# A change to a kernel

A Trainium2 kernel in raw Bass. Each change is traced through the code before it is run; then its result is given, and at the end why.

## The inputs

The reference program's inputs, by name, type and shape:

~~~text
x: float32 [4, 512, 256]
ctx_1024: float32 [4, 512, 256]
fside_BxSxS2_0: float32 [4, 512, 512]
mask_BxS2_ik0: int32 [4, 512]
g_xattn: float32 [2]
g_ffn: float32 [2]
L0_xattn_WQ_w: float32 [256, 256]
L0_xattn_WQ_b: float32 [256]
L0_xattn_WK_w: float32 [256, 256]
L0_xattn_WK_b: float32 [256]
L0_xattn_WV_w: float32 [256, 256]
L0_xattn_WV_b: float32 [256]
L0_xattn_WO_w: float32 [256, 256]
L0_xattn_WO_b: float32 [256]
L0_ffn_w_q: float32 [256, 512]
L0_ffn_w_k: float32 [256, 512]
L0_ffn_w_gate: float32 [256, 64]
L0_ffn_value_experts: float32 [8, 8, 256, 64]
L0_ffn_output_experts: float32 [8, 8, 64, 256]
L1_xattn_ln_gamma: float32 [256]
L1_xattn_ln_beta: float32 [256]
L1_xattn_w_q: float32 [256, 1024]
L1_xattn_w_kv: float32 [256, 2048]
L1_xattn_w_out: float32 [1024, 256]
L1_xattn_b_out: float32 [256]
L1_xattn_gate: float32 [1]
L1_ffn_w_q: float32 [2048, 256]
L1_ffn_keys: float32 [8, 64, 2, 128]
L1_ffn_expert_down: float32 [4096, 256]
L1_ffn_expert_up: float32 [4096, 256]
L1_ffn_norm_w: float32 [256]
~~~

## The kernel

This version passes the check below. Parts that the changes do not touch are left out, as marked.

~~~python
from contextlib import ExitStack
import numpy as np
import concourse.bass as bass
from concourse import mybir
F32 = mybir.dt.float32
BF16 = mybir.dt.bfloat16
I32 = mybir.dt.int32
U32 = mybir.dt.uint32
ALU = mybir.AluOpType
ACT = mybir.ActivationFunctionType
AX = mybir.AxisListType
P = 128
B, S, D = 4, 512, 256
QT = S // P
# ... lines 15 to 20 left out
        self.sem = ctx.enter_context(nc.semaphore(name))
# ... lines 22 to 32 left out
class Attention:
# ... lines 34 to 49 left out
        g, qt, j, _ = self.unit(u)
# ... lines 51 to 53 left out
    def keys(self, qt):
        return qt + 1 if self.causal else QT
# ... lines 56 to 63 left out
EHI, ELO = 128, 32
def build(nc, a, out):
    with ExitStack() as ctx:
        def sb(name, shape, dt=F32):
            return ctx.enter_context(nc.sbuf_tensor(name, shape, dt))
        def sem(name):
            return ctx.enter_context(nc.semaphore(name))
        banks = ctx.enter_context(nc.psum_tensor("banks", [P, 8, 512], F32))
# ... lines 72 to 75 left out
        m["ident"] = sb("ident", [P, P])
# ... lines 77 to 79 left out
        m["big1"] = sb("big1", [P, 8192])
# ... lines 81 to 83 left out
        m["work"] = sb("work", [P, 18800])
# ... lines 85 to 93 left out
    at = [0]
    region = m[key]
    def take(*shape):
        n = int(np.prod(shape))
        v = region[:, at[0]:at[0] + n]
        at[0] += n
        if len(shape) == 2:
            v = v.rearrange("p (a b) -> p a b", b=shape[1])
        elif len(shape) == 3:
            v = v.rearrange("p (a b c) -> p a b c", b=shape[1], c=shape[2])
        return v
# ... lines 105 to 141 left out
    def __init__(self, nc, ctx, m, name, take, second=None, tiles=QT, xstage=None, staged_used=None):
# ... lines 143 to 213 left out
def c_attention(nc, a, m):
    A = C_
    s, v = m["s"], weight_views(m)
    banks, ident, x = m["banks"], m["ident"], m["x"]
    SB = [banks[:, 2 * i:2 * i + 2, :] for i in range(2)]
    TB = [banks[:, 4 + i, :] for i in range(2)]
# ... lines 220 to 222 left out
    take = carve(m)
    DK, T, PAIR = A.dk, A.tiles, 2
    NS, ON = 4, 12
    STEPS = T * QT
    ctxT, vtok = c_context(m), carve(m, "wc")(QT, A.width)
    pT = carve(m, "big2")(2 * PAIR * QT, S)
    xstage, xnT = take(QT, D), [take(KC, S) for _ in range(2)]
    qT, kT = take(2, S), take(2, S)
    prob = take(NS * PAIR, S)
    onorm = take(ON, S)
    y, bo = take(2, D), take(D)
    low, rowsum, rinv = take(NS, PAIR), take(NS, PAIR), take(NS, PAIR)
    CW, HALF = 512, P // 2
    with ExitStack() as ctx:
# ... lines 237 to 243 left out
        p_ready, rinv_ready, normed = sig("probs_ready", 2 * STEPS), sig("rinv_ready", STEPS), sig("probs_normalised", STEPS)
        t_made = sig("probs_transposed", 2 * STEPS)
        pt0_ready, pt1_ready = sig("pT_first_ready", STEPS), sig("pT_second_ready", STEPS)
        av_made, on_ready = sig("av_made", T), sig("onorm_ready", T)
# ... lines 248 to 256 left out
        with nc.Block() as block:
# ... lines 258 to 265 left out
            def _(eng):
                def turn_x(b, c):
                    eng.wait_ge(norm.done.sem, norm.done.at(b, QT))
                    if b == 0 and c == 0:
                        bank = FB[0]
                    else:
                        bank = FB[1]
                    if b > 0:
                        eng.wait_ge(q_ready.sem, q_ready.at(b - 1, T - 1 + c))
                    for t in range(QT):
                        last = eng.transpose(bank[:, t * P:(t + 1) * P], xstage[:, t, c * P:(c + 1) * P], ident[:, :])
                    last.then_inc(xt_made.sem, 1)
                def keys(b, t):
# ... lines 279 to 290 left out
                def queries(b, t):
# ... lines 292 to 304 left out
                def values(b, c, kt, bank):
                    for kc in range(KC):
                        last = eng.matmul(bank, ctxT[:, kc, b * S + kt * P:b * S + (kt + 1) * P],
                                          wv[:, kc, c * CW:(c + 1) * CW], start=(kc == 0), stop=(kc == KC - 1))
                    last.then_inc(v_made.sem, 1)
# ... lines 310 to 410 left out
            def _(eng):
                def spread_probs(n, j):
# ... lines 413 to 417 left out
                    eng.activation(prob[:, n % NS * PAIR + j, :], SB[n % 2][:, j, :], ACT.Exp,
                                   bias=low[:, n % NS, j:j + 1], accum_out=rowsum[:, n % NS, j:j + 1]
# ... lines 420 to 427 left out
                def take_values(b, c, kt, bank):
                    eng.wait_ge(v_made.sem, v_made.at(b, c * QT + kt + 1))
                    if c == 1:
                        if b:
                            eng.wait_ge(av_made.sem, av_made.at(b - 1, T))
                    elif b:
                        eng.wait_ge(av_made.sem, av_made.at(b - 1, T // 2))
                    eng.activation(vtok[:, kt, c * CW:(c + 1) * CW], bank, ACT.Copy).then_inc(v_ready.sem, 1)
# ... lines 436 to 469 left out
            def _(eng):
                def take_x(b, c):
                    eng.wait_ge(xt_made.sem, xt_made.at(b, c + 1))
                    if b >= 2:
                        eng.wait_ge(q_made.sem, q_made.at(b - 2, T))
                    eng.tensor_scalar(xnT[b % 2][:, c, :], FB[0] if b == 0 and c == 0 else FB[1], m["cols"][:, 4 + c:5 + c],
                                      m["cols"][:, 6 + c:7 + c], ALU.mult, ALU.add).then_inc(xt_ready.sem, 1)
                def take_keys(b, t):
                    eng.wait_ge(k_made.sem, k_made.at(b, t + 1))
                    if b or t >= 2:
                        eng.wait_ge(s_made.sem, s_made.at(b, (t - 1) * QT))
                    eng.tensor_copy(kT[:, t % 2, :], FB[0]).then_inc(k_ready.sem, 1)
                def take_queries(b, t):
                    eng.wait_ge(q_made.sem, q_made.at(b, t + 1))
                    if b or t >= 2:
                        eng.wait_ge(s_made.sem, s_made.at(b, (t - 1) * QT))
                    eng.tensor_scalar(qT[:, t % 2, :], FB[1], DK ** -0.5, None, ALU.mult).then_inc(q_ready.sem, 1)
                def lowest(n):
                    eng.wait_ge(s_made.sem, s_made.at(0, n + 1))
                    if n >= NS:
                        eng.wait_ge(p_ready.sem, p_ready.at(0, 2 * (n - NS + 1)))
                    eng.tensor_reduce(low[:, n % NS, :], SB[n % 2], AX.X, ALU.max, negate=True).then_inc(low_ready.sem, 1)
                def normalise(n):
                    eng.wait_ge(p_ready.sem, p_ready.at(0, 2 * n + 2))
                    eng.reciprocal(rinv[:, n % NS, :], rowsum[:, n % NS, :]).then_inc(rinv_ready.sem, 1)
                    eng.wait_ge(rinv_ready.sem, rinv_ready.at(0, n + 1))
                    for j in range(PAIR):
                        one = prob[:, n % NS * PAIR + j, :]
                        last = eng.tensor_scalar(one, one, rinv[:, n % NS, j:j + 1], None, ALU.mult)
                    last.then_inc(normed.sem, 1)
# ... lines 500 to 546 left out
def b_attention(nc, a, m):
    A = B_
    s, v = m["s"], weight_views(m)
    banks, ident, x = m["banks"], m["ident"], m["x"]
    SB, TB = [banks[:, i, :] for i in range(2)], [banks[:, 2 + i, :] for i in range(2)]
# ... lines 552 to 555 left out
    take, wide, spare = carve(m), carve(m, "wc"), carve(m, "wab")
    DK, T, PAIR = A.dk, A.tiles, 2
    HALF = P // 2
    NS, NG = 3, 3
    STEPS, VU, GE = T * QT, QT * HB, A.groups * EB
# ... lines 561 to 567 left out
    prob, pT = take(NS * PAIR, S), take(PAIR, QT, S)
    scaled, spread = take(NG, EB * DK), take(NG, S)
    low, rowsum, rinv = take(NS, PAIR), take(NS, PAIR), take(NS, PAIR)
# ... lines 571 to 576 left out
    with ExitStack() as ctx:
# ... lines 578 to 587 left out
        p_ready, rinv_ready, normed = sig("probs_ready", STEPS), sig("rinv_ready", STEPS), sig("probs_gated", STEPS)
        t_made, pt0_ready, pt1_ready = sig("probs_transposed", STEPS), sig("pT_first_ready", STEPS), sig("pT_second_ready", STEPS)
        av_made, ot_ready = sig("av_made", T), sig("onT_ready", T)
# ... lines 591 to 598 left out
        with nc.Block() as block:
# ... lines 600 to 623 left out
            def _(eng):
                def turn_x(b, c):
                    eng.wait_ge(norm.done.sem, norm.done.at(b, QT))
                    if c == 1 and b:
                        eng.wait_ge(ot_ready.sem, ot_ready.at(b - 1, T - 1))
                    elif c == 1:
                        eng.wait_ge(xt_ready.sem, xt_ready.at(b, 1))
                    elif b:
                        eng.wait_ge(q_ready.sem, q_ready.at(b - 1, T))
                    for t in range(QT):
                        last = eng.transpose(FB[:, t * P:(t + 1) * P], xstage[:, t, c * P:(c + 1) * P], ident[:, :])
                    last.then_inc(xt_made.sem, 1)
# ... lines 636 to 642 left out
                def keys(b, t):
# ... lines 644 to 655 left out
                def queries(b, t):
                    if t >= 2:
                        eng.wait_ge(ot_ready.sem, ot_ready.at(b, t - 1))
                    else:
                        eng.wait_ge(k_ready.sem, k_ready.at(b, t + 1))
                    for kc in range(KC):
                        last = eng.matmul(FB, wq[:, kc, t * P:(t + 1) * P], xnT[:, kc, :],
                                          start=(kc == 0), stop=(kc == KC - 1))
                    last.then_inc(q_made.sem, 1)
# ... lines 665 to 671 left out
                def values(b, units):
# ... lines 673 to 803 left out
            def _(eng):
                def take_x(b, c):
                    eng.wait_ge(xt_made.sem, xt_made.at(b, c + 1))
                    if b:
                        eng.wait_ge(q_made.sem, q_made.at(b - 1, T))
                    eng.activation(xnT[:, c, :], FB, ACT.Copy).then_inc(xt_ready.sem, 1)
# ... lines 810 to 815 left out
                def take_keys(b, t):
                    eng.wait_ge(k_made.sem, k_made.at(b, t + 1))
                    if b or t >= 2:
                        eng.wait_ge(s_made.sem, s_made.at(b, (t - 1) * QT))
                    eng.activation(kT[:, t % 2, :], FB, ACT.Copy).then_inc(k_ready.sem, 1)
                def take_queries(b, t):
                    eng.wait_ge(q_made.sem, q_made.at(b, t + 1))
                    if b or t >= 2:
                        eng.wait_ge(s_made.sem, s_made.at(b, (t - 1) * QT))
                    eng.activation(qT[:, t % 2, :], FB, ACT.Copy, scale=-(DK ** -0.5)).then_inc(q_ready.sem, 1)
                def take_hits(b):
# ... lines 827 to 829 left out
                    eng.activation(hitT[b % 2][0:HB * EB, :], FB[0:HB * EB, :], ACT.Copy).then_inc(hit_ready.sem, 1)
                def spread_probs(qt, n):
                    L = P * (qt + 1)
                    eng.wait_ge(low_ready.sem, low_ready.at(0, n + 1))
                    if n >= NS:
                        eng.wait_ge(rinv_ready.sem, rinv_ready.at(0, n - NS + 1))
                    for j in range(PAIR):
                        one = prob[:, n % NS * PAIR + j, 0:L]
                        last = eng.activation(one, one, ACT.Exp, bias=low[:, n % NS, j:j + 1], scale=-1.0,
                                              accum_out=rowsum[:, n % NS, j:j + 1])
                    last.then_inc(p_ready.sem, 1)
                def take_probs(qt, n):
                    eng.wait_ge(t_made.sem, t_made.at(0, n + 1))
                    if n >= QT:
                        eng.wait_ge(av_made.sem, av_made.at(0, n // QT))
# ... lines 845 to 847 left out
                def take_out(b, t):
                    eng.wait_ge(av_made.sem, av_made.at(b, t + 1))
                    if b >= 2:
                        eng.wait_ge(sp_ready.sem, sp_ready.at(b - 2, GE))
                    eng.activation(onT[b % 2][:, t, :], FB, ACT.Copy).then_inc(ot_ready.sem, 1)
# ... lines 853 to 886 left out
            def _(eng):
# ... lines 888 to 907 left out
                def values(b):
                    for n in range(VU + 1):
# ... lines 910 to 921 left out
                        if w >= 0:
                            h, t = VALUES[w]
                            eng.wait_ge(val_scaled.sem, val_scaled.at(b, w + 1))
                            if w == 0 and b:
                                eng.wait_ge(av_made.sem, av_made.at(b - 1, T))
# ... lines 927 to 929 left out
                def lowest(qt, n):
                    L = P * (qt + 1)
                    eng.wait_ge(s_made.sem, s_made.at(0, n + 1))
                    if n >= NS:
                        eng.wait_ge(t_made.sem, t_made.at(0, n - NS + 1))
                        eng.wait_ge(p_ready.sem, p_ready.at(0, n - NS + 1))
                    for j in range(PAIR):
                        last = eng.tensor_tensor_reduce(prob[:, n % NS * PAIR + j, 0:L], SB[j][:, 0:L], cneg[:, S - L:S],
                                                        1.0, 3.0e38, ALU.add, ALU.min, low[:, n % NS, j:j + 1])
                    last.then_inc(low_ready.sem, 1)
                def gate_probs(b, t, qt, n):
                    L = P * (qt + 1)
                    eng.wait_ge(p_ready.sem, p_ready.at(0, n + 1))
                    eng.reciprocal(rinv[:, n % NS, :], rowsum[:, n % NS, :]).then_inc(rinv_ready.sem, 1)
                    eng.wait_ge(rinv_ready.sem, rinv_ready.at(0, n + 1))
                    for j in range(PAIR):
                        one, h = prob[:, n % NS * PAIR + j, 0:L], t * PAIR + j
# ... lines 947 to 949 left out
                def take_probs(qt, n):
                    eng.wait_ge(t_made.sem, t_made.at(0, n + 1))
                    if n >= QT:
                        eng.wait_ge(av_made.sem, av_made.at(0, n // QT))
# ... lines 954 to 1003 left out
def a_attention(nc, a, m):
    A = A_
    s, v = m["s"], weight_views(m)
    banks, ident, x = m["banks"], m["ident"], m["x"]
    SB, TB = [banks[:, j, :] for j in range(4)], banks[:, 4:6, :]
    OB, MB = banks[:, 6, :], banks[:, 7, :]
    wq, wk, wv, wo, bo = (v["A." + w] for w in ("wq", "wk", "wv", "wo", "bo"))
    gate = m["gates"][:, 0:1]
    take, big1, big2, wide = carve(m), carve(m, "big1"), carve(m, "big2"), carve(m, "wc")
    GH, DK, G, STRIP, HALF = A.group, A.dk, A.groups, A.strip, P // 2
    PER = G * QT
    LAST = B * PER
    ctxT, braw = big2(KC, B * S), big2(QT, S)
    vtok = [big1(QT, A.heads, STRIP) for _ in range(2)]
    onorm, whole = big1(2, S), [big1(KC, S) for _ in range(2)]
    pT = [wide(GH, QT, 2 * P) for _ in range(2)]
    prob = take(2, GH, S)
    qs, ks = take(G, S), take(G, S)
    qc, kc_ = take(2, S), take(2, S)
    oT = take(S)
    rows = [take(2, S) for _ in range(2)]
# ... lines 1025 to 1064 stand in the diff
    TOOK = {}
    for on_act in (True, False):
        for n, job in enumerate(job for job in JOBS if (job[0] in ON_ACT) == on_act):
            TOOK[job] = n + 1
    with ExitStack() as ctx:
        def sem(name):
            return ctx.enter_context(nc.semaphore("A_" + name))
        cols_loaded, wk_loaded, wq_loaded, wv_loaded = sem("cols_loaded"), sem("wk_loaded"), sem("wq_loaded"), sem("wv_loaded")
        wo_loaded, shift_step, shifted = sem("wo_loaded"), sem("shift_step"), sem("x_shifted")
        compacted = [sem(f"compacted_{g}") for g in range(G)]
        ctx_first, ctx_rest = sem("ctx_first_loaded"), sem("ctx_rest_loaded")
        mask_loaded, bias_loaded = sem("mask_loaded"), [sem(f"bias_loaded_{t}") for t in range(QT)]
        stat_step, root_step, newton_step, staged = sem("stat_step"), sem("root_step"), sem("newton_step"), sem("xn_staged")
        row_step, fold_step, fold_first = sem("row_step"), sem("fold_step"), sem("fold_first_step")
        ones_made = sem("ones_made")
        job_made, act_took, dve_took = sem("job_made"), sem("act_took"), sem("dve_took")
# ... lines 1081 to 1087 stand in the diff
            return (act_took if job[0] in ON_ACT else dve_took), TOOK[job]
        def bank_free(eng, job):
            sem_, count = took(JOBS[MADE[job] - 2])
            eng.wait_ge(sem_, count)
# ... lines 1092 to 1094 left out
        def fold_rows(eng, b):
# ... lines 1096 to 1098 left out
            if b >= 2:
                eng.wait_ge(dve_took, TOOK[("k", b - 2, 1)])
# ... lines 1101 to 1103 left out
            eng.tensor_scalar(mm, mraw, 0.0, None, ALU.is_equal).then_inc(row_step, 1)
            eng.tensor_scalar(mzero, mcraw, 0.0, None, ALU.is_equal).then_inc(row_step, 1)
            eng.wait_ge(row_step, n + 2)
            eng.tensor_scalar(rows[b % 2][:, 0, :], mm, -1.0, 1.0, ALU.mult, ALU.add).then_inc(row_step, 1)
            eng.tensor_scalar(rows[b % 2][:, 1, :], mm, scale, -scale, ALU.mult, ALU.add).then_inc(row_step, 1)
            eng.tensor_scalar(mcol, mzero, -1.0, 1.0, ALU.mult, ALU.add).then_inc(row_step, 1)
        def fold_bias(eng, b, t, done, n, keep, scratch):
# ... lines 1111 to 1114 left out
            if b >= 2:
                eng.wait_ge(low_ready, GH * PER * (b - 1))
# ... lines 1117 to 1123 left out
        with nc.Block() as block:
            @block.sync
            def _(eng):
                tokens = a["x"].rearrange("b (t p) d -> p (b t) d", p=P)
                context = a["ctxT"].rearrange("(c p) n -> p c n", p=P)
                def load_mask(b):
                    if b:
                        eng.wait_ge(row_step, ROWS * b)
                    eng.dma_start(mraw, a["mask"][b].rearrange("(a k) -> a k", a=1).to_broadcast([P, S])).then_inc(mask_loaded, 16)
                    eng.dma_start(mcraw, a["mask.cols"][b]).then_inc(mask_loaded, 16)
# ... lines 1134 to 1136 left out
                def move(whole, spread, job, b, t):
                    eng.wait_ge(dve_took, TOOK[job])
                    if b:
                        eng.wait_ge(s_made, PER * (b - 1) + 2 * QT * (t + 1))
# ... lines 1141 to 1146 left out
                def compact(b, g):
                    eng.wait_ge(dve_took, TOOK[("mult", G * b + g)])
                    if b >= 2:
                        eng.wait_ge(job_made, MADE[("out", b - 2, QT - 1)])
# ... lines 1151 to 1159 left out
                eng.dma_start(ctxT[:, :, 0:S], context[:, :, 0:S]).then_inc(ctx_first, 16)
# ... lines 1161 to 1167 left out
                eng.dma_start(ctxT[:, :, S:], context[:, :, S:]).then_inc(ctx_rest, 16)
# ... lines 1169 to 1175 left out
                for b in range(B):
# ... lines 1177 to 1185 left out
                    if b:
                        compact(b - 1, G - 1)
# ... lines 1188 to 1196 left out
                compact(B - 1, G - 1)
            @block.gpsimd
            def _(eng):
                def stage_x(b):
                    eng.wait_ge(newton_step, 4 * (b + 1))
                    eng.wait_ge(s["x_loaded"], 16)
                    eng.wait_ge(job_made, MADE[("x", b - 1, 1)])
# ... lines 1204 to 1207 left out
                def shift_x(b):
                    if b == 0:
                        eng.wait_ge(shift_step, 2)
                        eng.wait_ge(staged, QT)
                    else:
                        eng.wait_ge(staged, QT + b)
                    for t in range(QT):
                        xt = x[:, b * QT + t, :]
                        eng.tensor_tensor(xt, xt, shift, ALU.add).then_inc(shifted, 1)
                eng.memset(ident[:, :], 0.0).then_inc(s["identity_made"], 1)
                eng.wait_ge(s["identity_made"], 1)
                eng.affine_select(out=ident[:, :], in_=ident[:, :], compare_op=ALU.not_equal, fill=1.0,
                                  base=0, pattern=[[-1, P]], channel_multiplier=1).then_inc(s["identity_made"], 1)
                for i in range(2):
                    eng.memset(vtok[i][:, :, :, DK:STRIP], 1.0).then_inc(ones_made, 1)
                fold_rows(eng, 0)
# ... lines 1224 to 1232 stand in the diff
                    if b + 1 < B:
                        fold_rows(eng, b + 1)
            @block.tensor
            def _(eng):
                def keys_first():
                    eng.wait_ge(wk_loaded, 16)
                    eng.wait_ge(ctx_first, 16)
                    for kc in range(KC):
                        for j in range(GH):
                            last = eng.matmul(SB[0][STRIP * j:STRIP * (j + 1), :], wk[:, kc, DK * j:DK * j + STRIP],
                                              ctxT[:, kc, 0:S], start=(kc == 0), stop=(kc == KC - 1))
                    last.then_inc(job_made, 1)
                def queries_first():
                    eng.wait_ge(wq_loaded, 16)
                    eng.wait_ge(act_took, TOOK[("x", 0, 1)])
                    for kc in range(KC):
                        for j in range(GH):
                            last = eng.matmul(SB[3][STRIP * j:STRIP * (j + 1), :], wq[:, kc, DK * j:DK * j + STRIP],
                                              xnT[:, kc, :], start=(kc == 0), stop=(kc == KC - 1))
                    last.then_inc(job_made, 1)
                def turn_x(b, c, bank):
                    eng.wait_ge(staged, QT if b == 0 else QT + b)
                    if b:
                        eng.wait_ge(job_made, MADE[("q", b - 1, 1)])
                        bank_free(eng, ("x", b, c))
                    for t in range(QT):
                        last = eng.transpose(bank[:, t * P:(t + 1) * P], xstage[:, t, c * P:(c + 1) * P], ident[:, :])
                    last.then_inc(job_made, 1)
                def queries(b, t, bank):
                    if bank is MB and b + t:
                        bank_free(eng, ("q", b, t))
                    eng.wait_ge(act_took, TOOK[("x", b, 1)])
                    for kc in range(KC):
                        last = eng.matmul(bank, wq[:, kc, t * P:(t + 1) * P], xnT[:, kc, :],
                                          start=(kc == 0), stop=(kc == KC - 1))
                    last.then_inc(job_made, 1)
                def keys(b, t, bank):
                    if bank is MB:
                        bank_free(eng, ("k", b, t))
                    if b:
                        eng.wait_ge(ctx_rest, 16)
                    for kc in range(KC):
                        last = eng.matmul(bank, wk[:, kc, t * P:(t + 1) * P], ctxT[:, kc, b * S:(b + 1) * S],
                                          start=(kc == 0), stop=(kc == KC - 1))
                    last.then_inc(job_made, 1)
                def values(b, c, bank):
                    if bank is MB:
                        bank_free(eng, ("v", b, c))
                    else:
                        eng.wait_ge(wv_loaded, 16)
                    for i in range(2):
                        at = b * S + (2 * c + i) * P
# ... lines 1285 to 1287 left out
                    last.then_inc(job_made, 1)
                def constant():
                    bank_free(eng, ("const",))
                    eng.wait_ge(cols_loaded, 16)
                    eng.wait_ge(wo_loaded, 32)
                    for kc in range(KC):
# ... lines 1294 to 1308 stand in the diff
                            last = eng.matmul(MB[STRIP * j:STRIP * (j + 1), qt * P:(qt + 1) * P],
                                              rinv[:, g % 2, qt * GH + j:qt * GH + j + 1].to_broadcast([P, STRIP]),
                                              ident[:, :], start=True, stop=True)
                    last.then_inc(job_made, 1)
                def outputs(b, t, bank):
                    if bank is MB:
                        bank_free(eng, ("out", b, t))
                    if t == 0:
                        for g in range(G):
                            eng.wait_ge(compacted[g], 16 * GH * (b + 1))
# ... lines 1319 to 1321 left out
                    last.then_inc(job_made, 1)
                def scores(n):
                    b, i = divmod(n, PER)
                    g, qt = divmod(i, QT)
                    if n == 0:
                        eng.wait_ge(dve_took, TOOK[("qg",)])
                    elif qt == 0:
                        eng.wait_ge(strips[g], strips_at(b, g))
                    if n:
                        eng.wait_ge(low_ready, GH * n)
                    for j in range(GH):
                        r = slice(STRIP * j, STRIP * j + DK)
                        last = eng.matmul(SB[j], qs[r, g, qt * P:(qt + 1) * P], ks[r, g, :], start=True, stop=True)
                    last.then_inc(s_made, 1)
# ... lines 1336 to 1344 stand in the diff
                            for half in range(2):
                                r, at = slice(half * HALF, (half + 1) * HALF), (j * QT + kt) * HALF
                                last = eng.transpose(TB[:, half, at:at + HALF],
                                                     prob[r, n % 2, 2 * pair + j, kt * P:(kt + 1) * P], ident[r, r])
                    last.then_inc(t_made, 1)
# ... lines 1350 to 1356 stand in the diff
                    eng.wait_ge(act_took, TOOK[("v", b, part)])
                    if p == 0:
                        eng.wait_ge(ones_made, 2)
                    for kt in (2 * part, 2 * part + 1):
                        for j in range(GH):
                            last = eng.matmul(OB[STRIP * j:STRIP * (j + 1), p % 2 * 2 * P:(p % 2 + 1) * 2 * P],
                                              vtok[b % 2][:, kt, g * GH + j, :], pT[p % 2][:, j, kt, :],
                                              start=(kt == 0), stop=(kt == QT - 1))
                    last.then_inc(av_made, 1)
                eng.wait_ge(s["identity_made"], 2)
                keys_first()
                for c in range(KC):
                    turn_x(0, c, SB[1 + c])
                queries_first()
                for c in range(2):
# ... lines 1372 to 1411 stand in the diff
            def _(eng):
                def root(b):
                    eng.wait_ge(stat_step, (2 * QT + 1) * (b + 1))
                    eng.activation(lnv, ve, ACT.Ln).then_inc(root_step, 1)
# ... lines 1416 to 1418 left out
                    eng.activation(rstd, lnv, ACT.Exp, scale=-0.5).then_inc(root_step, 1)
                def take_x(b, c, bank):
                    eng.wait_ge(job_made, MADE[("x", b, c)])
                    eng.activation(xnT[:, c, :], bank, ACT.Copy).then_inc(act_took, 1)
                def take_values(b, c, bank):
                    eng.wait_ge(job_made, MADE[("v", b, c)])
                    if b >= 2:
                        eng.wait_ge(av_made, PER * (b - 1))
                    eng.activation(vtok[b % 2][:, 2 * c:2 * c + 2, :, 0:DK],
                                   bank.rearrange("p (t h r) -> p t h r", t=2, r=DK), ACT.Copy).then_inc(act_took, 1)
                def take_pair(n):
                    eng.wait_ge(t_made, 2 * n + 1)
                    if n >= 4 and n % 2 == 0:
                        eng.wait_ge(av_made, n - 2)
# ... lines 1433 to 1447 stand in the diff
                        eng.wait_ge(dve_took, TOOK[("mult", g - 1)])
                    eng.activation(oT, OB, ACT.Copy).then_inc(o_taken, 1)
                eng.wait_ge(s["scalars_loaded"], 16)
                eng.activation(m["gates"][:, 0:5], m["gates"][:, 0:5], ACT.Tanh).then_inc(s["scalars_ready"], 1)
                root(0)
                for c in range(KC):
# ... lines 1454 to 1481 stand in the diff
                    eng.bn_stats(stats[:, t, :], x[:, b * QT + t, :]).then_inc(stat_step, 1)
                    eng.wait_ge(stat_step, (2 * QT + 1) * b + 2 * t + 1)
                    eng.bn_aggr(mv[:, t, :], stats[:, t, :]).then_inc(stat_step, 1)
                def add_eps(b):
# ... lines 1486 to 1498 left out
                def take_first(job, out, bank, col, row):
                    eng.wait_ge(job_made, MADE[job])
                    eng.scalar_tensor_tensor(out=out, in0=bank, scalar=m["cols"][:, col:col + 1], in1=rows[0][:, row, :],
                                             op0=ALU.add, op1=ALU.mult).then_inc(dve_took, 1)
                def take_queries(b, t, bank):
                    eng.wait_ge(job_made, MADE[("q", b, t)])
                    eng.wait_ge(row_step, ROWS * (b + 1))
                    if b:
                        eng.wait_ge(strips[2 * t + 1], strips_at(b - 1, 2 * t + 1))
                        eng.wait_ge(strips[2 * t], strips_at(b - 1, 2 * t))
                    eng.scalar_tensor_tensor(out=qc[:, t, :], in0=bank, scalar=m["cols"][:, t:t + 1], in1=rows[b % 2][:, 1, :],
                                             op0=ALU.add, op1=ALU.mult).then_inc(dve_took, 1)
                def take_keys(b, t, bank):
                    eng.wait_ge(job_made, MADE[("k", b, t)])
                    eng.wait_ge(row_step, ROWS * (b + 1))
                    if b:
                        eng.wait_ge(strips[2 * t + 1], strips_at(b - 1, 2 * t + 1))
                        eng.wait_ge(strips[2 * t], strips_at(b - 1, 2 * t))
                    eng.scalar_tensor_tensor(out=kc_[:, t, :], in0=bank, scalar=m["cols"][:, 2 + t:3 + t], in1=rows[b % 2][:, 0, :],
                                             op0=ALU.add, op1=ALU.mult).then_inc(dve_took, 1)
                def lowest(n, j):
                    b, i = divmod(n, PER)
                    qt = i % QT
                    if j == 0:
                        eng.wait_ge(s_made, n + 1)
                        if n >= 2:
                            eng.wait_ge(t_made, 2 * (n - 2) + 2)
                        if n == 0:
                            eng.wait_ge(fold_first, FOLD)
                        elif i < QT:
                            eng.wait_ge(fold_step, fold_at(b, qt))
# ... lines 1530 to 1551 stand in the diff
                    eng.tensor_tensor(shift, MB[:, 0:D], bo, ALU.add).then_inc(dve_took, 1)
                    eng.wait_ge(dve_took, TOOK[("const",)])
                    eng.tensor_scalar(shift, shift, gate, None, ALU.mult).then_inc(shift_step, 2)
                def update(b, t, bank):
                    eng.wait_ge(job_made, MADE[("out", b, t)])
                    eng.wait_ge(shifted, QT * b + t + 1)
                    xt = x[:, b * QT + t, :]
                    eng.scalar_tensor_tensor(out=xt, in0=bank[:, 0:D], scalar=gate, in1=xt, op0=ALU.mult, op1=ALU.add
                                             ).then_inc(dve_took, 1)
# ... lines 1561 to 1570 left out
                eng.tensor_tensor(m["gates"][:, 5:6], m["gates"][:, 1:2], m["gates"][:, 4:5], ALU.mult
                                  ).then_inc(s["scalars_ready"], 1)
                eng.wait_ge(cols_loaded, 16)
                eng.wait_ge(row_step, ROWS)
# ... lines 1575 to 1603 stand in the diff
                        stat(b + 1, i)
                    if i == 4 and b + 1 < B:
# ... lines 1606 to 1615 stand in the diff
    s = m["s"]
    bank, ident, x = m["bank"], m["ident"], m["x"]
    HP, WP, UPP, XP = bank[0:2], bank[2:5], bank[5:7], bank[7]
    NT, NJ = B * QT, 4
# ... lines 1620 to 1624 left out
    take, wide, spare = carve(m), carve(m, "wc"), carve(m, "wab")
    down = carve(m, "big1")(KC * ELO, EHI)
# ... lines 1627 to 1636 left out
    G = [spare(ELO, P), take(ELO, P)]
# ... lines 1638 to 1648 left out
    every_other = ident.rearrange("p (n two) -> p two n", two=2)
    SELECT, PICK = 3, 5
    with ExitStack() as ctx:
        def sig(what, per):
            return Signal(nc, ctx, f"D_{what}", per)
        def sem(what):
            return ctx.enter_context(nc.semaphore("D_" + what))
# ... lines 1656 to 1659 left out
        STEPS = 43
# ... lines 1661 to 1675 left out
        with nc.Block() as block:
# ... lines 1677 to 1790 left out
            def _(eng):
                norm.all_parts(eng, 0, norm.on_scalar)
                for n in range(4):
                    kc, c = divmod(n, 2)
                    eng.wait_ge(fold_made, n + 1)
                    eng.activation(simw[:, kc, c * 512:(c + 1) * 512], bank[n][:, :], ACT.Copy).then_inc(fold_ready, 1)
                eng.wait_ge(norm.done.sem, norm.done.at(0, norm.done.per))
                def stage(i):
                    if xt_made.due(i - 1, 1):
                        eng.wait_ge(xt_made.sem, xt_made.at(i - 1, 1))
                    eng.activation(xstage, x[:, i, :] if isinstance(i, int) else x[:, bass.ds(i, 1), :].rearrange("p a d -> p (a d)"),
                                   ACT.Identity, scale=norm.rstd[:, bass.ds(i, 1)],
                                   bias=norm.shift[:, bass.ds(i, 1)]).then_inc(staged.sem, 1)
                def select(i, par):
                    eng.wait_ge(xt_made.sem, xt_made.at(i, 1))
                    for c in range(KC):
                        last = eng.activation(xnT[par][:, c, :], XP[:, c * P:(c + 1) * P], ACT.Copy,
                                              scale=m["cols"][:, 8 + c:9 + c])
                    last.then_inc(xt_ready.sem, 1)
                    for n in range(2):
# ... lines 1811 to 1813 left out
                        eng.activation(sims[:, n * HD:(n + 1) * HD, :],
                                       HP[n][:, :].rearrange("p (a b) -> p a b", b=NK), ACT.Copy).then_inc(sim_ready.sem, 1)
                def picks(i):
# ... lines 1817 to 1819 left out
                    eng.activation(sc, SP[:, 2 * NSEL:3 * NSEL], ACT.Copy).then_inc(selt_ready.sem, 1)
# ... lines 1821 to 2028 left out
~~~

## The check

Each version is built for the chip and then run in the instruction-level simulator with its race detector on. The run must end, and the outputs must be finite and agree with the reference within bounds. A version can fail by a data race, a semaphore race, a deadlock, NaN or inf, wrong values, a read of memory that it has not written, or a refusal by the build. The simulator fills memory that was never written with NaN and refuses most reads of bytes that still belong to an earlier tile.

## Change 1, to the kernel above

~~~diff
--- before.py
+++ after.py
@@ -1025,40 +1025,35 @@
     mm, bt = take(S), take(S)
     xstage, xnT = take(QT, D), take(KC, S)
     bneg = [big2(QT, S), take(QT, S)]
-    mraw, mcraw = take(S).bitcast(I32), take(QT).bitcast(I32)
+    mraw, mcraw = big1(S).bitcast(I32), take(QT).bitcast(I32)
     mcol, mzero = take(QT), take(QT)
-    low, rinv = take(2, GH), take(2, QT * GH)
+    low, rowsum, rinv = take(2, GH), take(2, QT * GH), take(2, QT * GH)
     stats, mv = take(QT, 6), take(QT, 2)
     ve, lnv, rstd, t1, t2 = (take(QT) for _ in range(5))
     shift = take(D)
     scale = DK ** -0.5
-    OUT_AT = (5, 6, 10, 13)
-    def first_slot(n):
+    OUT_AT = (5, 6, 10, 12)
+    def slot(n):
         b, i = divmod(n, PER)
         more = b + 1 < B
         if i % QT == 3:
-            return ("sum", (n - 7) // QT) if n >= 7 and (n - 7) // QT < B * G else None
-        if i % QT == 0:
-            return ("mult", (n - 8) // QT) if n >= 8 and (n - 8) // QT < B * G else None
-        if i in (1, 2) and b < B:
-            return ("q" if i == 1 else "k", b, 1)
+            return ("mult", (n - 7) // QT) if n >= 7 and (n - 7) // QT < B * G else None
+        if i in (0, 1) and b < B:
+            return ("q" if i == 0 else "k", b, 1)
         if n == 5:
             return ("const",)
         if i in OUT_AT and 0 < b < B:
             return ("out", b - 1, OUT_AT.index(i))
-        if i == 9 and more:
-            return ("x", b + 1, 1)
-        if i == 14 and more:
-            return ("v", b + 1, 1)
+        if more and i in (2, 13):
+            return ("k" if i == 2 else "q", b + 1, 0)
+        if more and i in (8, 9):
+            return ("x", b + 1, i - 8)
+        if more and i in (4, 14):
+            return ("v", b + 1, 0 if i == 4 else 1)
         return None
-    def second_slot(n):
-        b, i = divmod(n, PER)
-        if b + 1 >= B:
-            return None
-        return {3: ("k", b + 1, 0), 7: ("x", b + 1, 0), 11: ("q", b + 1, 0), 15: ("v", b + 1, 0)}.get(i)
     JOBS = [("kg",), ("x", 0, 0), ("x", 0, 1), ("qg",), ("v", 0, 0), ("v", 0, 1), ("k", 0, 0), ("q", 0, 0)]
-    for n in range(LAST + 5):
-        JOBS += [job for job in (first_slot(n), second_slot(n)) if job is not None]
+    for n in range(LAST + 4):
+        JOBS += [slot(n)] if slot(n) is not None else []
     JOBS += [("out", B - 1, t) for t in range(QT)]
     MADE = {job: n + 1 for n, job in enumerate(JOBS)}
     ON_ACT = ("x", "v")
@@ -1081,7 +1076,7 @@
         strips = [sem(f"strips_loaded_{g}") for g in range(G)]
         s_made, low_ready, p_ready = sem("scores_made"), sem("low_ready"), sem("probs_ready")
         t_made, pt_act, pt_dve = sem("probs_transposed"), sem("pT_by_scalar"), sem("pT_by_vector")
-        av_made, o_taken = sem("av_made"), sem("o_taken")
+        av_made, o_taken, rinv_ready = sem("av_made"), sem("o_taken"), sem("rinv_ready")
         def strips_at(b, g):
             return 128 * (b + 1) if g else 128 * b
         def took(job):
@@ -1224,9 +1219,10 @@
                 for t in range(1, QT):
                     fold_bias(eng, 0, t, fold_step, FOLD * (t - 1), mm, bt)
                 fold_rows(eng, 1)
-                shift_x(0)
                 for b in range(1, B):
                     stage_x(b)
+                    if b == 1:
+                        shift_x(0)
                     shift_x(b)
                     for t in range(QT):
                         fold_bias(eng, b, t, fold_step, fold_at(b, t) - FOLD, mm, bt)
@@ -1294,15 +1290,8 @@
                         last = eng.matmul(MB[:, 0:D], m["cols"][:, 12 + kc:13 + kc].to_broadcast([P, P]), wo[:, kc, :],
                                           start=(kc == 0), stop=(kc == KC - 1))
                     last.then_inc(job_made, 1)
-                def sums(g):
-                    bank_free(eng, ("sum", g))
-                    eng.wait_ge(o_taken, g + 1)
-                    for qt in range(QT):
-                        last = eng.matmul(MB[:, qt * GH:(qt + 1) * GH], oT[:, qt * P:(qt + 1) * P],
-                                          ident[:, DK::STRIP], start=True, stop=True)
-                    last.then_inc(job_made, 1)
                 def inverses(g):
-                    eng.wait_ge(dve_took, TOOK[("sum", g)])
+                    eng.wait_ge(rinv_ready, g + 1)
                     bank_free(eng, ("mult", g))
                     for qt in range(QT):
                         for j in range(GH):
@@ -1336,9 +1325,9 @@
                 def turn_probs(n, pair):
                     eng.wait_ge(p_ready, GH * n + 2 * pair + 2)
                     if pair:
-                        eng.wait_ge(pt_act, 2 * n + 1)
+                        eng.wait_ge(pt_act, n + 1)
                     elif n:
-                        eng.wait_ge(pt_act, 2 * n)
+                        eng.wait_ge(pt_act, n)
                         eng.wait_ge(pt_dve, n)
                     for j in range(2):
                         for kt in range(QT):
@@ -1350,7 +1339,7 @@
                 def weigh(p, part):
                     b, g = divmod(p // 2, G)
                     if part == 0:
-                        eng.wait_ge(pt_act, 2 * (2 * p + 2))
+                        eng.wait_ge(pt_act, 2 * p + 2)
                         eng.wait_ge(pt_dve, 2 * p + 2)
                         if p % 2 == 0 and p:
                             eng.wait_ge(o_taken, p // 2)
@@ -1372,40 +1361,36 @@
                     values(0, c, TB[:, c, :])
                 keys(0, 0, OB)
                 queries(0, 0, MB)
-                for n in range(LAST + 5):
+                for n in range(LAST + 4):
                     b, i = divmod(n, PER)
                     if n < LAST:
                         scores(n)
                     if 1 <= n <= LAST:
                         turn_probs(n - 1, 0)
                     if i % QT == 3 and n >= 7:
-                        sums((n - 7) // QT)
-                    if i % QT == 0 and n >= 8:
-                        inverses((n - 8) // QT)
+                        inverses((n - 7) // QT)
+                    if i == 0 and b < B:
+                        queries(b, 1, MB)
                     if i == 1 and b < B:
-                        queries(b, 1, MB)
-                    if i == 2 and b < B:
                         keys(b, 1, MB)
+                    if i == 2 and b + 1 < B:
+                        keys(b + 1, 0, MB)
+                    if i == 4 and b + 1 < B:
+                        values(b + 1, 0, MB)
                     if n == 5:
                         constant()
                     if i in OUT_AT and 0 < b < B:
                         outputs(b - 1, OUT_AT.index(i), MB)
-                    if i == 9 and b + 1 < B:
-                        turn_x(b + 1, 1, MB)
+                    if i in (8, 9) and b + 1 < B:
+                        turn_x(b + 1, i - 8, MB)
+                    if i == 13 and b + 1 < B:
+                        queries(b + 1, 0, MB)
                     if i == 14 and b + 1 < B:
                         values(b + 1, 1, MB)
                     if 1 <= n <= LAST:
                         turn_probs(n - 1, 1)
                     if n >= 3 and (n - 3) // 2 < LAST // 2:
                         weigh((n - 3) // 2, (n - 3) % 2)
-                    if i == 3 and b + 1 < B:
-                        keys(b + 1, 0, MB)
-                    if i == 7 and b + 1 < B:
-                        turn_x(b + 1, 0, MB)
-                    if i == 11 and b + 1 < B:
-                        queries(b + 1, 0, MB)
-                    if i == 15 and b + 1 < B:
-                        values(b + 1, 0, MB)
                 for t in range(QT):
                     outputs(B - 1, t, SB[t])
             @block.scalar
@@ -1433,15 +1418,13 @@
                     at = n % 2 * P
                     eng.activation(pT[n // 2 % 2][:, 0:2, :, at:at + P].rearrange("p j k (f q) -> p (j k) f q", f=2),
                                    TB.rearrange("p f (c q) -> p c f q", q=HALF), ACT.Copy).then_inc(pt_act, 1)
-                def take_half(n):
-                    eng.wait_ge(t_made, 2 * n + 2)
-                    at = n % 2 * P
-                    eng.activation(pT[n // 2 % 2][:, 2:4, :, at:at + HALF],
-                                   TB[:, 0, :].rearrange("p (j k q) -> p j k q", j=2, q=HALF), ACT.Copy).then_inc(pt_act, 1)
                 def spread_probs(n, j):
                     eng.wait_ge(low_ready, GH * n + j + 1)
-                    one = prob[:, n % 2, j, :]
-                    eng.activation(one, one, ACT.Exp, bias=low[:, n % 2, j:j + 1], scale=-1.0).then_inc(p_ready, 1)
+                    if n % QT == 0 and n >= 2 * QT:
+                        eng.wait_ge(rinv_ready, n // QT - 1)
+                    one, at = prob[:, n % 2, j, :], n % QT * GH + j
+                    eng.activation(one, one, ACT.Exp, bias=low[:, n % 2, j:j + 1], scale=-1.0,
+                                   accum_out=rowsum[:, n // QT % 2, at:at + 1]).then_inc(p_ready, 1)
                 def take_o(g):
                     eng.wait_ge(av_made, 4 * (g + 1))
                     if g:
@@ -1454,28 +1437,22 @@
                     take_x(0, c, SB[1 + c])
                 for c in range(2):
                     take_values(0, c, TB[:, c, :])
-                for n in range(LAST + 5):
+                for n in range(LAST + 4):
                     b, i = divmod(n, PER)
                     if 1 <= n <= LAST:
                         take_pair(n - 1)
                     for j in range(2 if n < LAST else 0):
                         spread_probs(n, j)
-                    if 1 <= n <= LAST:
-                        take_half(n - 1)
-                    if i == 9 and b + 1 < B:
-                        take_x(b + 1, 1, MB)
-                    if i == 14 and b + 1 < B:
-                        take_values(b + 1, 1, MB)
+                    if i in (8, 9) and b + 1 < B:
+                        take_x(b + 1, i - 8, MB)
+                    if i in (4, 14) and b + 1 < B:
+                        take_values(b + 1, 0 if i == 4 else 1, MB)
                     for j in range(2, GH if n < LAST else 2):
                         spread_probs(n, j)
                     if i == 4 and b + 1 < B:
                         root(b + 1)
                     if n >= 6 and (n - 6) % QT == 0:
                         take_o((n - 6) // QT)
-                    if i == 7 and b + 1 < B:
-                        take_x(b + 1, 0, MB)
-                    if i == 15 and b + 1 < B:
-                        take_values(b + 1, 0, MB)
             @block.vector
             def _(eng):
                 def stat(b, t):
@@ -1530,22 +1507,23 @@
                     eng.tensor_tensor_reduce(prob[:, n % 2, j, :], SB[j], bneg[b % 2][:, qt, :], 1.0, 3.0e38,
                                              ALU.add, ALU.min, low[:, n % 2, j:j + 1]).then_inc(low_ready, 1)
                 def invert(g):
-                    eng.wait_ge(job_made, MADE[("sum", g)])
+                    eng.wait_ge(p_ready, GH * QT * (g + 1))
                     if g >= 2:
                         eng.wait_ge(dve_took, TOOK[("mult", g - 2)])
-                    eng.reciprocal(rinv[:, g % 2, :], MB[:, 0:QT * GH]).then_inc(dve_took, 1)
+                    eng.reciprocal(rinv[:, g % 2, :], rowsum[:, g % 2, :]).then_inc(rinv_ready, 1)
                 def normalise(g):
                     eng.wait_ge(job_made, MADE[("mult", g)])
+                    eng.wait_ge(o_taken, g + 1)
                     if g >= 2:
                         eng.wait_ge(compacted[(g - 2) % G], 16 * GH * ((g - 2) // G + 1))
                     eng.tensor_tensor(onorm[:, g % 2, :], MB, oT, ALU.mult).then_inc(dve_took, 1)
-                def take_half(n):
+                def take_pair(n):
                     eng.wait_ge(t_made, 2 * n + 2)
                     if n >= 4 and n % 2 == 0:
                         eng.wait_ge(av_made, n - 2)
                     at = n % 2 * P
-                    eng.tensor_copy(pT[n // 2 % 2][:, 2:4, :, at + HALF:at + P],
-                                    TB[:, 1, :].rearrange("p (j k q) -> p j k q", j=2, q=HALF)).then_inc(pt_dve, 1)
+                    eng.tensor_copy(pT[n // 2 % 2][:, 2:4, :, at:at + P].rearrange("p j k (f q) -> p (j k) f q", f=2),
+                                    TB.rearrange("p f (c q) -> p c f q", q=HALF)).then_inc(pt_dve, 1)
                 def add_constant():
                     eng.wait_ge(job_made, MADE[("const",)])
                     eng.wait_ge(wo_loaded, 32)
@@ -1575,29 +1553,33 @@
                 take_first(("kg",), ks[:, 0, :], SB[0], 11, 0)
                 fold_bias(eng, 0, 0, fold_first, 0, prob[:, 1, 0, :], prob[:, 1, 1, :])
                 take_first(("qg",), qs[:, 0, :], SB[3], 10, 1)
-                for n in range(LAST + 5):
+                for n in range(LAST + 4):
                     b, i = divmod(n, PER)
-                    for j in range(2 if n < LAST else 0):
+                    for j in range(GH if n < LAST else 0):
                         lowest(n, j)
-                    if i % QT == 3 and n >= 7:
-                        invert((n - 7) // QT)
-                    for j in range(2, GH if n < LAST else 2):
-                        lowest(n, j)
+                        if j == 1 and i % QT == 0 and n >= QT:
+                            invert(n // QT - 1)
+                    if n == LAST:
+                        invert(B * G - 1)
                     if 1 <= n <= LAST:
-                        take_half(n - 1)
+                        take_pair(n - 1)
                     if n == 0:
                         take_keys(0, 0, OB)
                         take_queries(0, 0, MB)
-                    if i % QT == 0 and n >= 8:
-                        normalise((n - 8) // QT)
+                    if i % QT == 3 and n >= 7:
+                        normalise((n - 7) // QT)
+                    if i == 0 and b < B:
+                        take_queries(b, 1, MB)
                     if i == 1 and b < B:
-                        take_queries(b, 1, MB)
-                    if i == 2 and b < B:
                         take_keys(b, 1, MB)
+                    if i == 2 and b + 1 < B:
+                        take_keys(b + 1, 0, MB)
                     if n == 5:
                         add_constant()
                     if i in OUT_AT and 0 < b < B:
                         update(b - 1, OUT_AT.index(i), MB)
+                    if i == 13 and b + 1 < B:
+                        take_queries(b + 1, 0, MB)
                     if i < QT and b + 1 < B:
                         if n == 0:
                             eng.wait_ge(s["x_loaded"], 16)
@@ -1606,10 +1588,6 @@
                         add_eps(b + 1)
                     if i == 5 and b + 1 < B:
                         refine(b + 1)
-                    if i == 3 and b + 1 < B:
-                        take_keys(b + 1, 0, MB)
-                    if i == 11 and b + 1 < B:
-                        take_queries(b + 1, 0, MB)
                 for t in range(QT):
                     update(B - 1, t, SB[t])
 def product_key_experts(nc, a, m):
~~~

### Trace

1. The hunks, in order.
- Carving: `mraw` goes from work to `big1`; `rowsum` (2×16) is added in work; the two slot functions become one `slot(n)`; `OUT_AT` becomes (5, 6, 10, 12); the loops run to LAST+4.
- Semaphores: `rinv_ready` is added.
- GpSimd: `shift_x(0)` moves behind `stage_x(1)`.
- PE: `sums` is removed; `inverses` waits `rinv_ready`; the `pt_act` counts are halved; bank 7 (MB) jobs are rescheduled.
- ACT: its `take_half` is removed; `spread_probs` gains `accum_out` into `rowsum`; `take_x` and `take_values` move.
- DVE: `invert` reads `rowsum`; `normalise` waits `o_taken`; `take_pair` copies all of pair 1 from TB; the takes are reordered.

2. Space. The indices give G=4, PER=16, LAST=64, GH=4, STRIP=32, DK=16 and 16 heads. In floats, `big1` holds vtok 2·4·16·32=4096, onorm 1024, whole 2·1024=2048 and mraw 512, 7680 in all against 8192. Work loses 512 and gains 32. `mraw` shares no bytes with vtok, onorm or whole. Its rewrite is still held by `eng.wait_ge(row_step, ROWS * b)`. Closed.

3. Does `slot(n)` give the PE order? By i: 0 q(b,1); 1 k(b,1); 2 k(b+1,0); 3 mult; 4 v(b+1,0); 5 and 6 out, or const at n=5; 7 mult; 8 and 9 x; 10 out; 11 mult; 12 out; 13 q(b+1,0); 14 v(b+1,1); 15 mult. No i carries two jobs. At n=3 both sides give nothing (n>=7 fails). At n=67, (67-7)//4=15 is mult 15; n=64 to 66 give none, since b=4. The PE conditions are the same at every i. After the eight starting jobs, n=0 issues q(0,1), whose `bank_free` waits for q(0,0). MADE is right.

4. Do the takers follow TOOK? DVE: kg, qg, k00, q00, q01 (n=0), k01, k10, const (5), mult 0 (7), q10 (13), mult 2 (15). Each adds one to `dve_took`; `invert` no longer does and "sum" is no longer a job. ACT: x00, x01, v00, v01, v10 (4), x10 (8), x11 (9), v11 (14). Both match.

5. TB handshake. Pair 0 of step n is copied by ACT, `pt_act`=n+1; pair 1 by DVE, `pt_dve`=n+1. `turn_probs(n,1)` waits `pt_act` n+1 before overwriting banks 4 and 5, and `turn_probs(n,0)` waits `pt_dve` n. For n=5 those are 6 and 5. The Trainium skill calls two engines reading one PSUM bank × quadrant at once a collision; can ACT and DVE now meet? ACT's next read needs `t_made` 2n+3, which PE issues only after `pt_dve` n+1. The reads alternate.
`weigh(p,0)` waits 2p+2 on both, which covers steps 2p and 2p+1. Overwriting pT: at n=4 both copiers wait `av_made` 2, the end of p=0; at n=62, 60, the end of p=29, which used the same buffer (31%2 = 29%2). Closed.

6. Is the new DVE copy legal? The input view is [128, 8, 2, 64] over two PSUM banks, the output the same shape in SBUF, where j and k merge (strides 1024 and 256). It is one tensor input from PSUM, the partition comes only from dim 0, and VectorE may read PSUM. The element order matches the ACT copy: query f·64+q. Closed.

7. `rowsum`. `spread_probs(n,j)` writes column (n%4)·4+j of slot (n//4)%2. `invert(g)` waits `p_ready` 16(g+1), all of that group. Could ACT overwrite too early? At n=8 it waits `rinv_ready` 1, so `invert(0)` has finished; at n=60, 14, so `invert(13)`, same slot as group 15. n<8 has no earlier reader. `inverses` reads column qt·GH+j, the same layout. The sum runs over the 512 exponentials, queries on partitions, which is what the ones columns of vtok produced. Values agree.

8. `rinv`. `invert(g)` runs at n=4g+4 and waits for mult g-2, taken at n=4g-1, so earlier on its own queue. That take follows `job_made` of the PE read. `inverses(g)` waits `rinv_ready` g+1. `invert(15)` is at n==LAST, outside the empty j loop. Inverses are complete 0 to 15.

9. Deadlock around `invert`. At n=4, after lowest(4,1), DVE waits `p_ready` 16. ACT needs `low_ready` 16, given by lowest(3,3), and take_pair(2), whose transpose PE issues at n=3. PE at n=3 needs nothing of DVE's iteration 4. A middle trip, n=36: ACT's n=35 has no x or v job, and PE's inverses(7) needs `rinv_ready` 8, given at n=32. No cycle.

10. oT without `sums`. `take_o(g)` at n=4g+6 waits mult g-1 taken (n=4g+3). `normalise(g)` at 4g+7 now has its own `eng.wait_ge(o_taken, g + 1)`. This replaces the lost chain through `sums`. `weigh` for p=2g+2 at PE n=4g+7 waits `o_taken` g+1, incremented on the ACT side without any need of iteration 4g+7. The last ones: part 1 of p=31 at n=66, take_o(15) at 66, normalise(15) at 67. Closed.

11. Earlier values. v(b+1,0) is taken at i=4, ten or more steps before use. Is vtok free? For v(2,0) at n=20 the wait is `av_made` 16, reached by PE at n=18. For v(3,0) at n=36 it is 32, reached at n=34. v(1,0) at n=4 fills the unused vtok[1]. `values` has no ctx_rest wait, but keys(1,0) at n=2 on the same PE queue waits `ctx_rest` 16 first.

12. k(b+1,0) at i=2. `take_keys` needs ROWS(b+2) and the old moves. At n=2, fold_rows(1) precedes the moved `shift_x(0)`, so const at n=5 is not in the way. At n=18, fold_rows(2) needs newton_step 8 (n=5), `shift_step` (n=5) and bias folding. At n=34, fold_rows(3) needs newton_step 12 (n=21), k(1,1) (n=17) and `low_ready` 64. All are earlier. The order of moves, mask loads and compacts on the sync queue (lines 1177 to 1185 and 1188 to 1196) is left out. Relative to k(b+1,0), the DVE set before it (mult 4b-2, q(b,1), k(b,1)) is the same as in the old schedule.

13. q(b+1,0) now follows mult 4b+1 instead of preceding it. Normalise(4b+2) at 16b+15 needs compact(b,0); a move of q(b+1,0) ahead of that in the queue is satisfied at 16b+13. Scores(16b+16) needs strips[0], still after 16b+13. Neither placement makes a cycle.

14. `shift_x(0)` after `stage_x(1)`. They touch x batch 0 and batch 1. Can its `staged` QT wait be met wrongly by stage_x(1)'s increment? `stage_x(1)` first waits `job_made` of x(0,1), and PE issued that after `staged` QT. So all four earlier increments are known to have landed. `shifted` still rises in batch order, and update(0,0) at n=21 waits for it.

15. xnT and outputs. turn_x(b+1,0) at i=8 waits q(b,1) made at i=0; x(b+1,1) at i=9 precedes q(b+1,0) at 13. Outputs at i=5 need compact of mult 4b-1, taken at 16b+3. The last outputs go to SB banks whose readers finished before the last mult.

16. Weighing: no step leaves a fault. The riskiest new access is the `accum_out` write into a reused `rowsum` slot, closed by `eng.wait_ge(rinv_ready, n // QT - 1)`; next is oT in `normalise`, closed by its `o_taken` wait. Residual doubt is the unprinted sync order. The forecast is a pass.

Verdict before the run: it passes the check (chance of passing: 88 in 100).

### Result

The version passed the check.

## Why change 1 passed

A near version failed with a data race:

~~~text
RaceCondition: Single-core race (core 0)
READ(work) without proper synchronization with prior op WRITE(work) which is Activation instruction #361, but this READ is only synchronized with Activation instructions through #360.
Prior Instruction I-5300 : ACT Activation wait:S[A_dve_took]>=46 out=[dt.float32@work_set+10240:[[18800, 128], [1, 512]]] in=[dt.float32@banks_set+3072:[[4096, 128], [1, 512]], 0, 1, 0] func=ActivationFunctionType.Copy  update:S[A_o_taken]++1
[cut]
~~~

From that version to this one:

~~~diff
--- before.py
+++ after.py
@@ -1514,4 +1514,5 @@
                 def normalise(g):
                     eng.wait_ge(job_made, MADE[("mult", g)])
+                    eng.wait_ge(o_taken, g + 1)
                     if g >= 2:
                         eng.wait_ge(compacted[(g - 2) % G], 16 * GH * ((g - 2) // G + 1))
~~~

`normalise(g)` is the easiest place to break. It reads `oT`, written by ACT's `take_o(g)`. Formerly `sums(g)` waited `o_taken`, and `invert` waited its job, so DVE was ordered behind `oT`. Now `invert` waits `p_ready` and a count of DVE's own `dve_took`, and `inverses` waits `rinv_ready` and a free bank; neither waits `o_taken`. The added `eng.wait_ge(o_taken, g + 1)` restores the order.

The near version lacks that line. The writer named in its message waits `A_dve_took` >= 46, reads `banks_set+3072` (bank 6, `OB`) and increments `A_o_taken`: it is `take_o`. Counting DVE jobs, 46 is mult 14, so this is `take_o(15)`. The printed part of the message does not name the reader; it is likely `normalise(15)`.

Smaller g are ordered indirectly. At n=4g+7 DVE has run `take_pair(n-1)`, whose `t_made` wait follows PE's `pt_act` wait on an ACT copy queued after `take_o(g)`. For g=15, n=67, and `1 <= n <= LAST` gives no such copy. The last ACT instruction DVE has synchronised with is likely `take_pair(63)`, consistent with #360, while `take_o(15)` is #361.

The deciding rule comes from code and message: a cross-engine read needs a wait chain covering its writer.

On a chip. No chip run of this version is shown, and a pass in the simulator leaves that open.

The trace in hindsight. The forecast was right. Step 10 decided it: it found the chain lost with `sums` and closed it with the `o_taken` wait. It did not see that only g=15 depends on that wait alone, because earlier groups are covered through `take_pair`. Step 16 ranked `rowsum` reuse above `oT`; the near run shows the `oT` wait is indispensable, and removing the `rowsum` wait is not run.

Step 4 is false in one place: "mult 0 (7), q10 (13), mult 2 (15)" leaves out mult 1, taken at n=11 between mult 0 and q10. The orders still match.

Step 12 left the sync order in left-out lines open; the pass settles that doubt for the simulator only.

To carry over. When a change removes a block whose waits carried an ordering for a later read of another engine's output, check that read for every iteration. Take the drain trips especially, where the loop's other handshakes no longer run.
